# Splitting the per-edge row gathers between the Pool and SP queues: tail rows of five tiles per even group instead of whole tiles

A Trainium2 kernel in raw Bass, reviewed for correctness before it was run.

## The reference

~~~python
import numpy as np
import jax
import jax.numpy as jnp
def _softmax(x, axis=-1):
    return jax.nn.softmax(x, axis=axis)
def _gelu(x):
    return jax.nn.gelu(x, approximate=True)
def _silu(x):
    return jax.nn.silu(x)
def _sigmoid(x):
    return jax.nn.sigmoid(x)
def _layernorm(x, axis=-1, eps=1e-05):
    m = jnp.mean(x, axis=axis, keepdims=True)
    v = jnp.var(x, axis=axis, keepdims=True)
    return (x - m) / jnp.sqrt(v + eps)
def _scatter_add(tgt, idx, src, axis=0):
    return tgt.at[idx].add(src)
def _segment_sum(src, seg, n):
    return jax.ops.segment_sum(src, seg, n)
kernel_name = 'mk_gnn_preln_d1_gnn_r8_3d1fe4'
def setup_inputs(seed: int=0):
    np.random.seed(seed)
    _w = jnp.asarray
    def _rec_inputs():
        import jax
        import jax.numpy as jnp
        _gk = jax.random.key(seed)
        x = -0.0002117 + 1 * jax.random.normal(jax.random.fold_in(_gk, 1), (12500, 256), jnp.float32)
        src = jax.random.randint(jax.random.fold_in(_gk, 2), (200000,), 0, 12500, jnp.int32)
        dst = jax.random.randint(jax.random.fold_in(_gk, 3), (200000,), 0, 12500, jnp.int32)
        _o = jnp.argsort(dst, stable=True)
        src = src[_o]
        dst = dst[_o]
        return (x, src, dst)
    x, src, dst = _rec_inputs()
    def _L0_gnn_setup():
        import jax, jax.numpy as jnp
        import numpy as np
        N = 12500
        D = 256
        E = 37500
        BN_EPS = 1e-05
        def _batchnorm(x, gamma, beta):
            mean = jnp.mean(x, axis=0)
            var = jnp.var(x, axis=0)
            return (x - mean) * jax.lax.rsqrt(var + BN_EPS) * gamma + beta
        key = jax.random.key(seed)
        ks = jax.random.split(key, 8)
        h = jax.random.normal(ks[0], (N, D), dtype=jnp.float32)
        edge_index = jax.random.randint(ks[1], (2, E), 0, N, dtype=jnp.int64)
        W1 = jax.random.normal(ks[2], (D, 2 * D), dtype=jnp.float32) / np.sqrt(D)
        b1 = jnp.zeros((2 * D,), dtype=jnp.float32)
        g1 = jnp.ones((2 * D,), dtype=jnp.float32)
        bt1 = jnp.zeros((2 * D,), dtype=jnp.float32)
        W2 = jax.random.normal(ks[3], (2 * D, D), dtype=jnp.float32) / np.sqrt(2 * D)
        b2 = jnp.zeros((D,), dtype=jnp.float32)
        g2 = jnp.ones((D,), dtype=jnp.float32)
        bt2 = jnp.zeros((D,), dtype=jnp.float32)
        eps_gin = jnp.zeros((), dtype=jnp.float32)
        return {'h': h, 'edge_index': edge_index, 'W1': W1, 'b1': b1, 'g1': g1, 'bt1': bt1, 'W2': W2, 'b2': b2, 'g2': g2, 'bt2': bt2, 'eps_gin': eps_gin}
    _L0_gnn_all = _L0_gnn_setup()
    _L0_gnn_in = {k: v for k, v in _L0_gnn_all.items() if k in ('W1', 'b1', 'g1', 'bt1', 'W2', 'b2', 'g2', 'bt2', 'eps_gin')}
    del _L0_gnn_all
    return {'x': x, 'src': src, 'dst': dst, 'L0_gnn_W1': _L0_gnn_in['W1'], 'L0_gnn_b1': _L0_gnn_in['b1'], 'L0_gnn_g1': _L0_gnn_in['g1'], 'L0_gnn_bt1': _L0_gnn_in['bt1'], 'L0_gnn_W2': _L0_gnn_in['W2'], 'L0_gnn_b2': _L0_gnn_in['b2'], 'L0_gnn_g2': _L0_gnn_in['g2'], 'L0_gnn_bt2': _L0_gnn_in['bt2'], 'L0_gnn_eps_gin': _L0_gnn_in['eps_gin']}
def reference(x, src, dst, L0_gnn_W1, L0_gnn_b1, L0_gnn_g1, L0_gnn_bt1, L0_gnn_W2, L0_gnn_b2, L0_gnn_g2, L0_gnn_bt2, L0_gnn_eps_gin):
    import jax
    import jax.numpy as jnp
    def _L0_gnn_ref(h, edge_index, W1, b1, g1, bt1, W2, b2, g2, bt2, eps_gin):
        import jax, jax.numpy as jnp
        import numpy as np
        N = 12500
        D = 256
        E = 37500
        BN_EPS = 1e-05
        def _batchnorm(x, gamma, beta):
            mean = jnp.mean(x, axis=0)
            var = jnp.var(x, axis=0)
            return (x - mean) * jax.lax.rsqrt(var + BN_EPS) * gamma + beta
        src, dst = (edge_index[0], edge_index[1])
        agg = jax.ops.segment_sum(h[src], dst, num_segments=N)
        z = (1.0 + eps_gin) * h + agg
        t = jnp.dot(z, W1) + b1
        t = jax.nn.relu(_batchnorm(t, g1, bt1))
        conv_out = jnp.dot(t, W2) + b2
        out = jax.nn.relu(_batchnorm(conv_out + h, g2, bt2))
        return out
    edge_index = jnp.stack([src, dst])
    h = jnp.maximum(_layernorm(x, axis=-1), 0.0)
    x = x + _L0_gnn_ref(h, edge_index, L0_gnn_W1, L0_gnn_b1, L0_gnn_g1, L0_gnn_bt1, L0_gnn_W2, L0_gnn_b2, L0_gnn_g2, L0_gnn_bt2, L0_gnn_eps_gin)
    return x
_drawn_inputs = setup_inputs
def setup_inputs(seed=0):
    import zlib
    import numpy as np
    out = dict(_drawn_inputs(seed))
    spreads = {'L0_gnn_b1': (0.0, 0.8),
     'L0_gnn_g1': (1.0, 0.2),
     'L0_gnn_bt1': (0.0, 0.302),
     'L0_gnn_b2': (0.0, 0.8),
     'L0_gnn_g2': (1.0, 0.2),
     'L0_gnn_bt2': (0.0, 0.1)}
    factors = {}
    for name, (base, spread) in spreads.items():
        noise = np.random.default_rng([zlib.crc32(name.encode()), seed]).standard_normal(out[name].shape)
        drawn = base * np.exp(spread * noise) if base else spread * noise
        out[name] = jnp.asarray(drawn.astype(out[name].dtype))
    for name, factor in factors.items():
        out[name] = (out[name] * factor).astype(out[name].dtype)
    return out
~~~

## The kernel before

This version passed the check below.

Parts that the change does not touch are left out, as marked.

~~~python
import concourse.bass as bass
from concourse import mybir
from contextlib import ExitStack
P = 128
D = 256
F = 512
DB, FB = D // P, F // P
GT = 8
PG = 2
SLOTS = GT * PG
RG = 4
W = 96
HALF = (W - 1) / 2
LN_EPS = BN_EPS = 1e-5
BANK = 512
Q = 4
QN = Q * P
TB = 3
XU = 8
XW = Q * D
X_FIRST = 4
X_EARLY = 16
SP_EIGHTHS = 6
ACT_EIGHTHS = 3
H_FROM = 30
H_NODES = 14
HB = 4
COPIES_FROM = H_FROM + 1
LAST = 4
HALF_G = GT // 2
ROW_BUFS = 3
PIECE = 16
AT_ONCE = 32
QUAD = 4
ROW_BYTES = 4 * D
def ceil(a, b):
    return -(-a // b)
def build(nc, x, src, dst, W1, b1, g1, bt1, W2, b2, g2, bt2, eps_gin, out):
    f32, i32 = mybir.dt.float32, mybir.dt.int32
    ALU = mybir.AluOpType
    ACT = mybir.ActivationFunctionType
    X = mybir.AxisListType.X
    N, E = x.shape[0], src.shape[0]
    NI = ceil(E, P * SLOTS)
    NT = ceil(N, P)
    assert NI == NT and NI >= 4 and N % 4 == 0 and NI * PG <= BANK
    LASTN = N - P * (NT - 1)
    NG, NE = NI * PG, NI * SLOTS
    TILES = ceil(E, P)
    assert ceil(TILES, GT) == NG
    EB = ceil(NE, P)
    FULLB = E // (P * P)
    RROWS = E // P - FULLB * P
    REDGE = E % P
    NZ = NT * P + W
    GW = max(w for w in range(1, BANK + 1) if N % w == 0)
    NW = N // GW
    NQF, NQ = N // QN, ceil(N, QN)
    TAILN = N - NQF * QN
    assert NT % Q == 2 and TAILN == P + LASTN
    ctx = ExitStack()
    with ctx:
        def sb(name, shape, dt=f32):
            return ctx.enter_context(nc.sbuf_tensor(name, shape, dt))
        def sem(name):
            return ctx.enter_context(nc.semaphore(name))
        at_dram = nc.dram_tensor("row_at", (EB, P, P), i32, kind="Internal").ap()
        x_bytes = x.rearrange("n d -> (n d)").bitcast(mybir.dt.uint8)
        h_dram = nc.dram_tensor("h_rows", (N, D), f32, kind="Internal").ap()
        h_bytes = h_dram.rearrange("n d -> (n d)").bitcast(mybir.dt.uint8)
        H_ACT = H_FROM - 1
        def eighths(q, n):
            return q * n // 8
        per_tile = P // PIECE
        sp_groups = []
        while True:
            done = ceil(8 * per_tile * (len(sp_groups) + 1), SP_EIGHTHS)
            if done > H_NODES or 2 * (done - 1) + 6 >= H_FROM:
                break
            sp_groups.append(2 * (done - 1) + 6)
        SP_X = len(sp_groups)
        while True:
            done = ceil(8 * per_tile * (len(sp_groups) - SP_X + 1), SP_EIGHTHS) + H_NODES
            if 2 * (done - 1) + 6 >= NG - 4:
                break
            sp_groups.append(2 * (done - 1) + 6)
        act_groups = []
        while True:
            done = ceil(8 * per_tile * (len(act_groups) + 1), ACT_EIGHTHS) + H_ACT
            if done - 1 + 4 >= NG - 4:
                break
            act_groups.append(done - 1 + 4)
        t_dram = nc.dram_tensor("t_T", (NQ, P, FB, QN), f32, kind="Internal").ap()
        aggT = sb("aggT", [P, DB, NZ])
        n_early, n_w1, n_sel = max(FB * NQ * 6, 384 + 2 * NG + P), DB * F, 2 * GT * W
        n_tb, n_zt = FB * QN, DB * QN
        WORK = 7 * XW
        ONCE = [n_early, n_w1, n_sel, n_tb, n_zt, D]
        MAIN = [WORK, sum(ONCE), 2 * EB * P + NE, 3 * GT * D]
        AHEAD2 = NQF - 1
        U_AT = X_EARLY * XW
        X_AFTER_T = (WORK + sum(ONCE[:3])) // XW
        TIN_AT = sum(MAIN[:3]) + GT * D
        assert TIN_AT >= U_AT + 2 * FB * QN and TIN_AT + 2 * FB * QN == sum(MAIN) and 2 * FB * QN == HB * 4 * D
        assert NQF * XW <= sum(MAIN) and AHEAD2 * 6 <= NT * P + W - N
        arena = sb("arena", [P, sum(MAIN)])
        work, once, tables, ring = (arena[:, sum(MAIN[:n]):sum(MAIN[:n + 1])] for n in range(4))
        assert WORK >= max(4 * EB * P, 3 * GT * D + 4 * D) and FB * TAILN <= EB * P and n_zt <= EB * P
        u = arena[:, U_AT:U_AT + 2 * FB * QN].rearrange("p (b f n) -> p b f n", b=2, n=QN)
        tin = arena[:, TIN_AT:sum(MAIN)].rearrange("p (b f n) -> p b f n", b=2, n=QN)
        st2 = aggT[:, :, N:N + AHEAD2 * 6]
        rows = [a.rearrange("p (k d) -> p k d", d=D) for a in
                (ring[:, 0:GT * D], ring[:, GT * D:2 * GT * D], work[:, 0:GT * D], work[:, GT * D:2 * GT * D],
                 work[:, 2 * GT * D:3 * GT * D])]
        hb = [a[:, n * 4 * D:(n + 1) * 4 * D].rearrange("p (j d) -> p j d", d=D) for a in
              (ring[:, 2 * GT * D:3 * GT * D], work[:, 2 * GT * D:3 * GT * D]) for n in (0, 1)]
        quads = [ring[:, 2 * GT * D + n * QUAD * D:2 * GT * D + (n + 1) * QUAD * D].rearrange("p (j d) -> p j d", d=D)
                 for n in (0, 1)]
        assert (NT - H_NODES) % QUAD == 0 and 2 * QUAD == GT
        after_rows = [work[:, 3 * GT * D + n * D:3 * GT * D + (n + 1) * D] for n in range(4)]
        tab_i = [work[:, n * EB * P:(n + 1) * EB * P].bitcast(i32).rearrange("p (b e) -> p b e", e=P) for n in (0, 1)]
        tab_f = [work[:, (2 + n) * EB * P:(3 + n) * EB * P].rearrange("p (b e) -> p b e", e=P) for n in (0, 1)]
        piece = [once[:, sum(ONCE[:n]):sum(ONCE[:n + 1])] for n in range(len(ONCE))]
        spare = piece[3]
        g_row, g_h = spare[:, 0:D], spare[:, D:2 * D]
# ... lines 126 to 129 left out
        g_idx = spare[:, 1632:1633].bitcast(i32)
        src_i = tables[:, 0:EB * P].bitcast(i32)
        dst_f = tables[:, EB * P:2 * EB * P]
        rel = tables[:, 2 * EB * P:2 * EB * P + NE]
        rel_g = rel.rearrange("p (g k) -> p g k", k=GT)
        idx = sb("idx", [P, SLOTS], i32)
        base_i = sb("base_i", [1, NG], i32)
        sel = piece[2].rearrange("p (b k w) -> p b k w", b=2, w=W)
        early_ = piece[0]
        first_i = early_[0:SLOTS, 0:P].bitcast(i32)
        first_f = early_[0:SLOTS, P:2 * P]
        row0 = early_[:, 2 * P:3 * P]
        base_f = early_[:, 384:384 + NG]
        sched = early_[:, 384 + NG:384 + 2 * NG].bitcast(i32)
        iota_w = sb("iota_w", [P, W])
        ident = sb("ident", [P, P])
        prm = early_[0:18, 384 + 2 * NG:384 + 2 * NG + P]
        prmT = sb("prmT", [P, 18])
        b1T, g1T, bt1T = prmT[:, 0:4], prmT[:, 4:8], prmT[:, 8:12]
# ... lines 149 to 152 left out
        flag = sb("flag", [1, 1], i32)
        st = sb("st", [P, 2, GT, 6])
        mv = sb("mv", [P, 2, GT, 2])
        nb = sb("nb", [P, 2, GT])
        pst = sb("pst", [P, 4, 6])
        pmv = sb("pmv", [P, 2, 4, 2])
        pnb = sb("pnb", [P, 2, 4])
        xt = (piece[5], after_rows[2])
        xst = sb("xst", [P, 6])
        xmv = sb("xmv", [P, 2])
        xnb = sb("xnb", [P, 1])
        hx = after_rows[3]
        zt = [a.rearrange("p (f n) -> p f n", n=QN) for a in (piece[4], tables[:, EB * P:EB * P + n_zt])]
        tb = piece[3].rearrange("p (f n) -> p f n", n=QN)
        tb_last = tables[:, 0:FB * TAILN].rearrange("p (f n) -> p f n", n=TAILN)
        win_sb = [a[0:W, :] for a in after_rows[0:2]]
        W1s = piece[1].rearrange("p (k n) -> p k n", n=F)
        assert COPIES_FROM % 2 == 1 and COPIES_FROM > max(H_ACT, 2 * H_NODES + 2, NQ + 2)
        W2s = sb("W2s", [P, FB, D])
        st1 = piece[0][:, 0:FB * NQ * 6].rearrange("p (f s) -> p f s", f=FB)
        x_tail = aggT[:, :, 0:QN]
        rl = [W2s.rearrange("p f d -> p (f d)").rearrange("p (f n) -> p f n", n=QN),
              sb("rl_odd", [P, DB, QN])]
        last1 = sb("last1", [P, FB, 15])
        last2 = sb("last2", [P, DB, 3 + 6 * (NQ - AHEAD2)])
        rl_odd = rl[1].rearrange("p f n -> p (f n)")
        sp_rows = [rl_odd[:, b * D:(b + 1) * D] for b in range(ROW_BUFS)]
        sp_at = [rl_odd[0:1, ROW_BUFS * D + b * P:ROW_BUFS * D + (b + 1) * P].bitcast(i32) for b in (0, 1)]
        w2_early = W2s.rearrange("p f d -> p (f d)")
        act_rows = [w2_early[:, b * D:(b + 1) * D] for b in range(ROW_BUFS)]
        act_at = [w2_early[0:1, ROW_BUFS * D + b * P:ROW_BUFS * D + (b + 1) * P].bitcast(i32) for b in (0, 1)]
        mv1 = sb("mv1", [P, FB, 2])
        sc1 = sb("sc1", [P, FB])
        sh1 = sb("sh1", [P, FB])
        tmp1 = sb("tmp1", [P, FB])
        mv2 = sb("mv2", [P, DB, 2])
        sc2 = sb("sc2", [P, DB])
        sh2 = sb("sh2", [P, DB])
        tmp2 = sb("tmp2", [P, DB])
        ps = ctx.enter_context(nc.psum_tensor("ps", [P, 8, BANK], f32))
        win_ps = [ps[0:W, b, 0:D] for b in (0, 1)]
        winT_ps = ps[:, 2, 0:DB * W].rearrange("p (f w) -> p f w", w=W)
        hT_ps, hT_last = (a.rearrange("p (f n) -> p f n", n=P) for a in (ps[:, 3, 0:D], ps[:, 7, P:P + D]))
        t_ps = [ps[:, 4 + b, :] for b in range(TB)]
        tr_ps = [[ps[:, 2 + b, :] for b in (0, 1)], [ps[:, 4 + b, :] for b in (0, 1)]]
        misc_ps = ps[:, 6, :]
        base_ps = ps[:, 1, 0:NG]
        zero_ps = ps[:, 0, :].rearrange("p (f n) -> p f n", f=DB)
        prm_ps = ps[:, 5, P:P + 18]
# ... lines 202 to 215 left out
        s_idx0, s_idx = sem("s_idx0"), sem("s_idx")
        s_rows = [sem(f"s_rows{r}") for r in range(RG)]
        s_half = [[sem(f"s_half{g}_{h}") for h in (0, 1)] for g in range(LAST)]
        s_sprows = [sem(f"s_sprows{b}") for b in range(ROW_BUFS)]
        s_actrows = [sem(f"s_actrows{b}") for b in range(ROW_BUFS)]
        s_actat = [sem(f"s_actat{b}") for b in (0, 1)]
        s_spat = [sem(f"s_spat{b}") for b in (0, 1)]
        s_at, s_atd = sem("s_at"), sem("s_atd")
        s_pl = [sem(f"s_pl{b}") for b in range(HB)]
        s_hd = [sem(f"s_hd{b}") for b in range(HB)]
        s_pbn, s_pmv, s_psd, s_prs, s_pst, s_pn = (sem(n) for n in ("s_pbn", "s_pmv", "s_psd", "s_prs", "s_pst", "s_pn"))
        s_bn, s_mv, s_sd, s_rstd, s_st, s_h, s_sel, s_agg, s_add = (
            sem(n) for n in ("s_bn", "s_mv", "s_sd", "s_rstd", "s_st", "s_h", "s_sel", "s_agg", "s_add"))
        s_xt = [sem("s_xt_even"), sem("s_xt_odd")]
        s_quad = [sem("s_quad_even"), sem("s_quad_odd")]
        s_ev, s_wT = sem("s_ev"), sem("s_wT")
        s_xbn, s_xmv, s_xsd, s_xrs, s_xst, s_hx, s_hT, s_hTc, s_zt, s_t, s_tb, s_tst, s_td = (
            sem(n) for n in ("s_xbn", "s_xmv", "s_xsd", "s_xrs", "s_xst", "s_hx", "s_hT", "s_hTc", "s_zt",
                             "s_t", "s_tb", "s_tst", "s_td"))
        s_td_full, s_td_tail = sem("s_td_full"), sem("s_td_tail")
        s_part1, s_part2 = sem("s_part1"), sem("s_part2")
        s_bn1, s_bn2, s_root1, s_root2 = sem("s_bn1"), sem("s_bn2"), sem("s_root1"), sem("s_root2")
        s_tin = [sem(f"s_tin{b}") for b in range(2)]
        s_u, s_c, s_y, s_yst = sem("s_u"), sem("s_c"), sem("s_y"), sem("s_yst")
        s_x = [sem(f"s_x{b}") for b in range(XU)]
        s_o = sem("s_o")
        s_rl, s_oT, s_sum = sem("s_rl"), sem("s_oT"), sem("s_sum")
        NTR = ceil(EB, 4)
        ZW = D
        ZV = 20 * ZW
        ZA = [ZV, ZV + NZ // 4, ZV + NZ * 5 // 12, NZ]
        def wait_apart(eng, s, value):
            eng.wait_ge(s, value)
            eng.sem_inc(s_apart, 1)
        def sp_tile(g, k):
            return g in sp_groups and k == GT - 1
        def act_tile(g, k):
            return g in act_groups and k == GT - 2
        def half_rows(g, k):
            return s_half[g - NG + LAST][k // HALF_G]
        def pool_tiles(g):
            return sum(not sp_tile(g, k) and not act_tile(g, k) for k in range(tiles_of(g)))
        def slot(g):
            return 4 if g % RG == 1 and g >= H_FROM else g % RG
        def rows_of(g, k):
            if sp_tile(g, k):
                return sp_rows[sp_groups.index(g) % ROW_BUFS]
            if act_tile(g, k):
                return act_rows[act_groups.index(g) % ROW_BUFS]
            return rows[slot(g)][:, k, :]
        def row_pieces(first, end, tiles):
            return [divmod(n, P // PIECE) for n in range(first, min(end, tiles * P // PIECE))]
        def batch_rows(b):
            return P if b < NQF else TAILN // 4
        def batch_parts(b):
            return row_parts(batch_rows(b))
        def batch_count(b):
            return 16 * sum(len(batch_parts(j)) for j in range(b % HB, b + 1, HB))
        def batch_nodes(a, b, first, end):
            return a[b * QN + 4 * first:b * QN + 4 * end, :].rearrange("(p j) d -> p j d", j=4)
        NQUAD = (NT - H_NODES) // QUAD
        def quad_count(k):
            return 16 * (k // 2 + 1 + (k == NQUAD - 1))
        def quad_tile(c):
            k, j = divmod(c - H_NODES, QUAD)
            return quads[k % 2][:, j, :]
        def wait_h(eng):
            for b in range(NQ - HB, NQ):
                wait_apart(eng, s_hd[b % HB], batch_count(b))
        def wait_rows(eng, g):
            eng.wait_ge(s_rows[g % RG], 16 * sum(pool_tiles(j) for j in range(g % RG, g + 1, RG)))
            if g in sp_groups:
                j = sp_groups.index(g)
                eng.wait_ge(s_sprows[j % ROW_BUFS], 16 * P * (j // ROW_BUFS + 1))
            if g in act_groups:
                j = act_groups.index(g)
                eng.wait_ge(s_actrows[j % ROW_BUFS], 16 * P * (j // ROW_BUFS + 1))
        def tiles_of(g):
            return min(GT, TILES - g * GT)
        TAB_LOADS = 16 * (bool(FULLB) + bool(RROWS) + bool(REDGE))
        def at_least(i, least):
            return not isinstance(i, int) or i >= least
        def over(eng, first, n, body):
            for i in range(min(first, n)):
                body(i)
            if n > first:
                with eng.Fori(first, n) as i:
                    body(i)
        def chunks(eng, un, n_full, body, tail):
            rounds = n_full // un
            def round_(r):
                for k in range(un):
                    body(r * un + k, k, r)
            if rounds:
                over(eng, 1, rounds, round_)
            for q in range(rounds * un, n_full):
                body(q, q % un, q // un)
# ... lines 313 to 318 left out
        def last_order(i):
            return (NQF, TAILN // 4) if i == 0 else (i - 1, P)
        def row_parts(rows_):
            return [(0, rows_)] if rows_ % 16 == 0 else [(0, rows_ // 16 * 16), (rows_ // 16 * 16, rows_)]
        def x_loaded(i):
            return 16 * sum(len(row_parts(last_order(j)[1])) for j in range(i % XU, i + 1, XU))
        block = ctx.enter_context(nc.Block())
        @block.sync
        def _(sp):
            sp.dma_start(idx[:, 0:1], src[0:P].rearrange("(p e) -> p e", e=1)).then_inc(s_idx0, 16)
            sp.dma_start(first_i, src[0:SLOTS * P].rearrange("(t e) -> t e", e=P)).then_inc(s_first, 16)
            if FULLB:
# ... lines 331 to 334 left out
            for n, a in ((1, dst), (0, src)):
                at = FULLB * P * P
                if RROWS:
                    sp.dma_start(tab_i[n][0:RROWS, FULLB, :], a[at:at + RROWS * P].rearrange("(p e) -> p e", e=P)
                                 ).then_inc(s_tab[n], 16)
                if REDGE:
                    at += RROWS * P
                    sp.dma_start(tab_i[n][RROWS:RROWS + 1, FULLB, 0:REDGE], a[at:E].rearrange("(p e) -> p e", p=1)
                                 ).then_inc(s_tab[n], 16)
            r = 0
# ... lines 345 to 352 left out
            def load_node_tile(c, n=P):
                if c == 1:
                    sp.wait_ge(s_add, 1)
                if c >= 2:
                    sp.wait_ge(s_hx, c - 1)
                sp.dma_start(xt[c % 2][0:n, :], x[bass.ds(c * P, n), :]).then_inc(s_xt[c % 2], 16)
            def load_quad(k):
                if k >= 2:
                    sp.wait_ge(s_hT, H_NODES + QUAD * (k - 1))
                first = H_NODES + QUAD * k
                n = QUAD if k < NQUAD - 1 else QUAD - 1
                sp.dma_start(quads[k % 2][:, 0:n, :],
                             h_dram[first * P:(first + n) * P, :].rearrange("(j p) d -> p j d", p=P)
                             ).then_inc(s_quad[k % 2], 16)
                if n < QUAD:
                    sp.dma_start(quad_tile(NT - 1)[0:LASTN, :], h_dram[N - LASTN:N, :]).then_inc(s_quad[k % 2], 16)
            def store_t(q):
                sp.wait_ge(s_tb, FB * (q + 1))
                if q < NQF:
                    sp.dma_start(t_dram[q, :, :, :], tb[:, :, :]).then_inc(s_td if q < NQF - 1 else s_td_full, 16)
                else:
                    sp.dma_start(t_dram[q, :, :, 0:TAILN], tb_last[:, :, :]).then_inc(s_td_tail, 16)
            def load_x(i):
                k, r = i % XU, i // XU
                if r:
                    sp.wait_ge(s_x[k], x_loaded(i - XU))
                q, n = last_order(i)
                for a, b in row_parts(n):
                    sp.dma_start(x_place(i)[a:b, :, :],
                                 x[q * QN + 4 * a:q * QN + 4 * b, :].rearrange("(p b k) d -> p b (k d)", b=2, k=2)
                                 ).then_inc(s_x[k], 16)
            def load_at(j):
                b, p = divmod(sp_groups[j] * GT + GT - 1, P)
                sp.dma_start(sp_at[j % 2], at_dram[b, p:p + 1, :]).then_inc(s_spat[j % 2], 16)
            row_regs = []
            def load_rows(j, m):
                if m == 0:
                    if j + 1 < len(sp_groups):
                        load_at(j + 1)
                    if j >= ROW_BUFS:
                        sp.wait_ge(s_agg, sp_groups[j - ROW_BUFS] + 1)
                    sp.wait_ge(s_spat[j % 2], 16 * (j // 2 + 1))
                if m * PIECE % AT_ONCE == 0:
                    regs = [sp.alloc_register(f"row{j}_{m}_{k}") for k in range(AT_ONCE)]
                    sp.reg_load(regs, sp_at[j % 2][0:1, m * PIECE:m * PIECE + AT_ONCE])
                    row_regs.extend(regs)
                for k in range(PIECE):
                    e = m * PIECE + k
                    reg = row_regs.pop(0)
                    at = sp.snap(reg, donate=True, min_val=0, max_val=(N - 1) * ROW_BYTES)
                    a = x_bytes if j < SP_X else h_bytes
                    sp.dma_start(sp_rows[j % ROW_BUFS][e:e + 1, :].bitcast(mybir.dt.uint8),
                                 a[bass.ds(at, ROW_BYTES)].rearrange("(p e) -> p e", p=1)
                                 ).then_inc(s_sprows[j % ROW_BUFS], 16)
                    sp.free_register(reg)
            sp.wait_ge(s_at, 1)
            sp.dma_start(at_dram.rearrange("b p e -> p b e"), tab_i[0]).then_inc(s_atd, 16)
            def pieces_of_pass(c):
                if c < H_NODES:
                    return row_pieces(eighths(SP_EIGHTHS, c), eighths(SP_EIGHTHS, c + 1), SP_X)
                c -= H_NODES
                return [(SP_X + j, m) for j, m in row_pieces(eighths(SP_EIGHTHS, c), eighths(SP_EIGHTHS, c + 1),
                                                            len(sp_groups) - SP_X)]
            def load_t(q, k, r, n=QN):
                if at_least(q, 2):
                    sp.wait_ge(s_u, FB * (q - 1))
                sp.dma_start(tin[:, k % 2, :, 0:n],
                             t_dram[bass.ds(q, 1), :, :, 0:n].rearrange("c p f n -> p (c f) n")
                             ).then_inc(s_tin[k % 2], 16)
            T_AHEAD = 2
            for c in range(NT):
                if c == NT - 1:
                    store_t(NQF - 2)
                if c < H_NODES:
                    load_node_tile(c)
                elif c == H_NODES:
                    wait_h(sp)
                    load_quad(0)
                    load_quad(1)
                elif (c - H_NODES) % QUAD == 2 and (c - H_NODES) // QUAD + 2 < NQUAD + 1:
                    k = (c - H_NODES) // QUAD + 1
                    if k >= 2:
                        load_quad(k)
                if 2 * Q < c < NT - 1 and c % Q == 1:
                    q = (c - 2 * Q - 1) // Q
                    if q == NQF - 3:
                        sp.wait_ge(s_td, 16 * q)
                        load_t(0, 0, 0)
                    store_t(q)
                if c == 0:
                    sp.wait_ge(s_trc[0], NTR)
                    sp.wait_ge(s_trc[1], NTR)
                    for b in (2, 3):
                        sp.dma_start(hb[b], batch_nodes(x, b, 0, P)).then_inc(s_pl[b], 16)
                    sp.wait_ge(s_atd, 16)
                    load_at(0)
                for j, m in pieces_of_pass(c):
                    load_rows(j, m)
            sp.wait_ge(s_agg, act_groups[-1] + 1)
            sp.dma_start(W2s[:, :, :], W2.rearrange("(k p) n -> p k n", p=P)).then_inc(s_w, 16)
            sp.wait_ge(s_add, NG)
            sp.wait_ge(s_hT, NT)
            load_t(1, 1, 0)
            store_t(NQF - 1)
            for q in range(X_FIRST):
                load_x(q)
            store_t(NQF)
            sp.wait_ge(s_td, 16 * (NQF - 1))
            sp.wait_ge(s_bn1, 1)
            for q in range(NQF):
                if q == NQF - 1:
                    sp.wait_ge(s_td_full, 16)
                if q >= T_AHEAD:
                    load_t(q, q, 0)
                if X_FIRST + q == X_AFTER_T:
                    sp.wait_ge(s_td_full, 16)
# ... lines 469 to 474 left out
            at_u = U_AT // XW
            in_1, in_0 = ceil(TIN_AT + FB * QN, XW), (U_AT + 2 * FB * QN) // XW
            for m, end, s, v in ((in_1, NQF, s_u, FB * (last[1] + 1)),
                                 (in_0, in_1, s_u, FB * (last[0] + 1)),
# ... lines 479 to 494 left out
            for b in (0, 1):
                sp.wait_ge(s_sum, NQ + b)
                sp.dma_start(out[q * QN:q * QN + 4 * n, :].rearrange("(p b k) d -> p b (k d)", b=2, k=2)[:, b, :],
                             x_place(NQ - 1)[:, b, :]).then_inc(s_o, 16)
            sp.wait_ge(s_o, 16 * (2 + sum(len(row_parts(last_order(i)[1])) for i in range(NQ - 1))))
        @block.gpsimd
        def _(pool):
            nc.gpsimd.memset(tab_i[0][:, EB - 1, :], 0).then_inc(s_pad, 1)
            nc.gpsimd.memset(tab_i[1][:, EB - 1, :], N).then_inc(s_pad, 1)
            nc.gpsimd.memset(ident[:, :], 0.0).then_inc(s_ident, 1)
            pool.wait_ge(s_ident, 1)
            nc.gpsimd.affine_select(out=ident[:, :], in_=ident[:, :], compare_op=ALU.not_equal, fill=1.0, base=0,
                                    pattern=[[-1, P]], channel_multiplier=1).then_inc(s_ident, 1)
            nc.gpsimd.iota(sched, pattern=[[P, NI], [0, PG]], base=-P,
                           channel_multiplier=0).then_inc(s_iota, 1)
            nc.gpsimd.iota(iota_w[:, :], pattern=[[1, W]], base=0, channel_multiplier=0,
                           allow_small_or_imprecise_dtypes=True).then_inc(s_iota, 1)
            def gather(g):
                if g == PG:
                    pool.wait_ge(s_trc[1], NTR)
                    wait_apart(pool, s_trc[0], NTR)
                    wait_apart(pool, s_atd, 16)
                if g >= RG:
                    wait_apart(pool, s_agg, g - RG + 1)
                if g == H_FROM:
                    wait_h(pool)
                for k in range(tiles_of(g)):
                    if sp_tile(g, k) or act_tile(g, k):
                        continue
                    t = g * GT + k
                    if t == 0:
                        wait_apart(pool, s_idx0, 16)
                    if t == 1:
                        wait_apart(pool, s_idx, 1)
                    at = idx[:, t:t + 1] if g < PG else src_i[:, t:t + 1]
                    nc.gpsimd.indirect_dma_start(
                        out=rows[slot(g)][:, k, :], out_offset=None, in_=(x if g < H_FROM else h_dram)[:, :],
                        in_offset=bass.IndirectOffsetOnAxis(ap=at, axis=0)
                        ).then_inc(s_rows[g % RG] if g < NG - LAST else half_rows(g, k), 16)
            for g in range(RG):
                gather(g)
            pool.wait_ge(s_flag, 1)
            ok = pool.value_load(flag[0:1, 0:1], min_val=0, max_val=1)
            with pool.If(ok < 1):
                nc.gpsimd.iota(g_iota, pattern=[[1, GW]], base=0, channel_multiplier=0,
                               allow_small_or_imprecise_dtypes=True).then_inc(s_iota, 1)
                with pool.Fori(0, TILES) as t:
                    wait_apart(pool, s_gi, t + 1)
                    nc.gpsimd.indirect_dma_start(
                        out=g_row, out_offset=None, in_=x[:, :],
                        in_offset=bass.IndirectOffsetOnAxis(ap=g_idx, axis=0)).then_inc(s_gr, 16)
            for g in range(RG, NG):
                gather(g)
        @block.vector
        def _(dve):
            V = nc.vector
# ... lines 551 to 559 left out
            def scale_and_shift(mean, std, shift, s_root, s_inv, s_done, v):
# ... lines 561 to 563 left out
                V.scalar_tensor_tensor(shift, mean, -1.0, std, ALU.mult, ALU.mult).then_inc(s_done, 1)
            done = [0]
            def own(instruction):
                done[0] += 1
                instruction.then_inc(s_par, 1)
                dve.wait_ge(s_par, done[0])
            def zero(first, end):
                for n in range(first, end):
# ... lines 572 to 579 left out
            dve.wait_ge(s_firstT, 1)
            V.tensor_copy(idx[:, 1:SLOTS], misc_ps[:, 1:SLOTS]).then_inc(s_idx, 1)
            zero(2, 8)
            dve.wait_ge(s_tab[1], TAB_LOADS)
# ... lines 584 to 588 left out
            def statistics(g):
                n = tiles_of(g)
                wait_rows(dve, g)
                partial_moments([rows_of(g, k) for k in range(n)], [st[:, g % 2, k, :] for k in range(n)],
# ... lines 593 to 609 left out
            def selection(g):
                if g >= 2:
                    dve.wait_ge(s_agg, g - 1)
                V.tensor_tensor(sel[:, g % 2, :, :],
                                rel[:, g * GT:(g + 1) * GT].unsqueeze(2).to_broadcast([P, GT, W]),
                                iota_ps.unsqueeze(1).to_broadcast([P, GT, W]), ALU.is_equal).then_inc(s_sel, 1)
            zero(8, 20).then_inc(s_zero, 1)
            statistics(0)
# ... lines 618 to 634 left out
            own(V.tensor_reduce(flag_f[:, :], flag_ps, X, ALU.min))
            V.tensor_scalar(flag[:, :], flag_f[:, :], HALF, None, ALU.is_ge).then_inc(s_flag, 1)
            V.tensor_copy(prmT[:, :], prm_ps).then_inc(s_par, 1)
            V.tensor_scalar(eps1[:, :], eps1[:, :], 1.0, None, ALU.add).then_inc(s_par, 1)
            dve.wait_ge(s_par, done[0] + 2)
            V.tensor_copy(base_i[:, :], misc_ps[0:1, 0:NG]).then_inc(s_pre, 1)
            dve.wait_ge(s_flag, 1)
            ok = dve.value_load(flag[0:1, 0:1], min_val=0, max_val=1)
            dve.wait_ge(s_zero, 4)
            dve.wait_ge(s_pre, 2)
            with dve.If(ok < 1):
                dve.wait_ge(s_iota, 3)
                V.memset(g_nb, 0.0).then_inc(s_gd, 1)
                with dve.Fori(0, TILES) as t:
                    own = t * (4 + 2 * NW) + 1
                    dve.wait_ge(s_gd, own)
                    V.tensor_copy(g_idx, src_i[:, bass.ds(t, 1)]).then_inc(s_gi, 1)
                    V.tensor_copy(g_dst, dst_f[:, bass.ds(t, 1)]).then_inc(s_gd, 1)
                    dve.wait_ge(s_gr, 16 * t + 16)
                    V.bn_stats(g_stat, g_row).then_inc(s_gd, 1)
# ... lines 655 to 662 left out
                    with dve.Fori(0, NW) as w:
# ... lines 664 to 666 left out
                        dve.wait_ge(s_gm, n + 1)
                        V.tensor_scalar(g_dst, g_dst, float(-GW), None, ALU.add).then_inc(s_gd, 1)
                        dve.wait_ge(s_gp, n + 1)
                        z = aggT[:, :, bass.ds(w * GW, GW)]
# ... lines 671 to 698 left out
            def z_tile(c):
                n, q, at = rows_of_node_tile(c), c // Q, c % Q * P
                dve.wait_ge(s_hT, c + 1)
                dve.wait_ge(s_add, min(PG * (c + 2), NG))
                if q >= 2 and c % Q == 0:
                    dve.wait_ge(s_t, FB * (q - 1))
# ... lines 705 to 730 left out
            def as_partial(last_, blocks, chunks_, s_part):
                dve.wait_ge(s_part, blocks + 1)
                V.tensor_scalar(last_[:, :, 2], last_[:, :, 2], float(chunks_ * QN), None, ALU.mult).then_inc(s_part, 1)
            def keep_hT(c):
                n = rows_of_node_tile(c)
# ... lines 736 to 739 left out
            def keep_window(w):
                dve.wait_ge(s_agg, w + 1)
                dve.wait_ge(s_ev, w)
                dve.wait_ge(s_wT, w - 1)
# ... lines 744 to 874 left out
        def _(act):
            S = nc.scalar
# ... lines 877 to 882 left out
            act.wait_ge(s_tabf[0], 1)
            S.activation(tab_i[0], tab_f[0], ACT.Copy, scale=float(ROW_BYTES)).then_inc(s_at, 1)
            zero_step(1)
            for b in range(NTR):
                w = min(4, EB - 4 * b) * P
                act.wait_ge(s_tr[0], b + 1)
                S.copy(src_i[:, 4 * b * P:4 * b * P + w], tr_ps[0][b % 2][:, 0:w]).then_inc(s_trc[0], 1)
            def root(g):
                act.wait_ge(s_mv, g + 1)
# ... lines 892 to 895 left out
            def root_node_tile(c):
                n = rows_of_node_tile(c)
                act.wait_ge(s_xmv, c + 1)
                S.activation(xmv[0:n, 1:2], xmv[0:n, 1:2], ACT.Sqrt, bias=LN_EPS).then_inc(s_xsd, 1)
            def normalise(g, first=0, end=GT):
                if first == 0:
                    act.wait_ge(s_st, g + 1)
# ... lines 903 to 940 left out
            def keep_window(w):
                act.wait_ge(s_agg, w + 1)
                if w >= 2:
                    act.wait_ge(s_wT, w - 1)
# ... lines 945 to 959 left out
            with act.If(ok < 1):
# ... lines 961 to 965 left out
                act.wait_ge(s_gend, 1)
            def load_at(j):
                b, p = divmod(act_groups[j] * GT + GT - 2, P)
                act.dma_start(act_at[j % 2], at_dram[b, p:p + 1, :]).then_inc(s_actat[j % 2], 16)
            row_regs = []
            def load_rows(j, m):
                if m == 0:
                    if j + 1 < len(act_groups):
                        load_at(j + 1)
                    if j >= ROW_BUFS:
                        act.wait_ge(s_agg, act_groups[j - ROW_BUFS] + 1)
                    act.wait_ge(s_actat[j % 2], 16 * (j // 2 + 1))
                if m * PIECE % AT_ONCE == 0:
# ... lines 979 to 981 left out
                for k in range(PIECE):
# ... lines 983 to 985 left out
                    act.dma_start(act_rows[j % ROW_BUFS][e:e + 1, :].bitcast(mybir.dt.uint8),
                                  h_bytes[bass.ds(at, ROW_BYTES)].rearrange("(p e) -> p e", p=1)
                                  ).then_inc(s_actrows[j % ROW_BUFS], 16)
                    act.free_register(reg)
            act.wait_ge(s_atd, 16)
# ... lines 991 to 1071 left out
        def _(pe):
            T = nc.tensor
# ... lines 1074 to 1088 left out
            pe.wait_ge(s_par, 2)
            T.matmul(misc_ps[:, 0:NG], row0, dst_f[:, 0:NE:GT], start=True, stop=True).then_inc(s_base, 1)
            table(0, range(1, NTR))
            def aggregate(g):
# ... lines 1093 to 1100 left out
                for k in range(n):
                    if g >= NG - LAST and k % HALF_G == 0:
                        pe.wait_ge(half_rows(g, k), 16 * min(HALF_G, n - k))
                    last = T.matmul(win_ps[g % 2], sel[:, g % 2, k, :], rows_of(g, k),
                                    start=k == 0, stop=k == n - 1)
                last.then_inc(s_agg, 1)
            def transpose_window(w):
                pe.wait_ge(s_ev, w + 1)
# ... lines 1109 to 1113 left out
            def transpose_h(c):
# ... lines 1115 to 1123 left out
                if c == NT - 1:
                    pe.wait_ge(s_sel, NG)
                hT = hT_ps if c < NT - 1 else hT_last
                for f in range(DB):
# ... lines 1128 to 1228 left out
_INS = ["x", "src", "dst", "L0_gnn_W1", "L0_gnn_b1", "L0_gnn_g1", "L0_gnn_bt1", "L0_gnn_W2", "L0_gnn_b2",
        "L0_gnn_g2", "L0_gnn_bt2", "L0_gnn_eps_gin"]
def kernel(**inputs):
# ... lines 1232 to 1236 left out
    for name in _INS:
# ... lines 1238 to 1241 left out
        args.append(nc.dram_tensor(f"in_{name}", a.shape, mybir.dt.from_np(a.dtype), kind="ExternalInput").ap())
    out = nc.dram_tensor("out", inputs["x"].shape, mybir.dt.float32, kind="ExternalOutput").ap()
# ... lines 1244 to 1247 left out
~~~

## The change

Pool's indirect gathers are relieved by the SP queue, which until now fetched one whole 128-row tile for a few widely spaced groups. The new version has SP fetch 31 tail rows (16, 8, 4, 2 and 1) of tiles 2, 1, 0, 3 and 4 in every even group from 40 to 188. Pool's indirect DMA for those tiles stops at row `n`. SP reads byte offsets from `at_dram` into registers and writes the rows into the same `rows[slot(g)]` tile, so the separate `sp_rows` buffers disappear.

~~~diff
--- before.py
+++ after.py
@@ -19,9 +19,10 @@
 XU = 8
 XW = Q * D
 X_FIRST = 4
 X_EARLY = 16
-SP_EIGHTHS = 6
+EDGES = ((2, 112), (1, 120), (0, 124), (3, 126), (4, 127))
+EDGE_FROM = 40
 ACT_EIGHTHS = 3
 H_FROM = 30
 H_NODES = 14
 HB = 4
@@ -71,20 +72,10 @@
         H_ACT = H_FROM - 1
         def eighths(q, n):
             return q * n // 8
         per_tile = P // PIECE
-        sp_groups = []
-        while True:
-            done = ceil(8 * per_tile * (len(sp_groups) + 1), SP_EIGHTHS)
-            if done > H_NODES or 2 * (done - 1) + 6 >= H_FROM:
-                break
-            sp_groups.append(2 * (done - 1) + 6)
-        SP_X = len(sp_groups)
-        while True:
-            done = ceil(8 * per_tile * (len(sp_groups) - SP_X + 1), SP_EIGHTHS) + H_NODES
-            if 2 * (done - 1) + 6 >= NG - 4:
-                break
-            sp_groups.append(2 * (done - 1) + 6)
+        edge_groups = list(range(EDGE_FROM, NG - 6, 2))
+        EDGE_ROWS = sum(P - n for _, n in EDGES)
         act_groups = []
         while True:
             done = ceil(8 * per_tile * (len(act_groups) + 1), ACT_EIGHTHS) + H_ACT
             if done - 1 + 4 >= NG - 4:
@@ -175,9 +166,8 @@
               sb("rl_odd", [P, DB, QN])]
         last1 = sb("last1", [P, FB, 15])
         last2 = sb("last2", [P, DB, 3 + 6 * (NQ - AHEAD2)])
         rl_odd = rl[1].rearrange("p f n -> p (f n)")
-        sp_rows = [rl_odd[:, b * D:(b + 1) * D] for b in range(ROW_BUFS)]
         sp_at = [rl_odd[0:1, ROW_BUFS * D + b * P:ROW_BUFS * D + (b + 1) * P].bitcast(i32) for b in (0, 1)]
         w2_early = W2s.rearrange("p f d -> p (f d)")
         act_rows = [w2_early[:, b * D:(b + 1) * D] for b in range(ROW_BUFS)]
         act_at = [w2_early[0:1, ROW_BUFS * D + b * P:ROW_BUFS * D + (b + 1) * P].bitcast(i32) for b in (0, 1)]
@@ -246,21 +236,19 @@
         ZA = [ZV, ZV + NZ // 4, ZV + NZ * 5 // 12, NZ]
         def wait_apart(eng, s, value):
             eng.wait_ge(s, value)
             eng.sem_inc(s_apart, 1)
-        def sp_tile(g, k):
-            return g in sp_groups and k == GT - 1
+        def gathered(g, k):
+            return dict(EDGES).get(k, P) if g in edge_groups else P
         def act_tile(g, k):
             return g in act_groups and k == GT - 2
         def half_rows(g, k):
             return s_half[g - NG + LAST][k // HALF_G]
         def pool_tiles(g):
-            return sum(not sp_tile(g, k) and not act_tile(g, k) for k in range(tiles_of(g)))
+            return sum(not act_tile(g, k) for k in range(tiles_of(g)))
         def slot(g):
             return 4 if g % RG == 1 and g >= H_FROM else g % RG
         def rows_of(g, k):
-            if sp_tile(g, k):
-                return sp_rows[sp_groups.index(g) % ROW_BUFS]
             if act_tile(g, k):
                 return act_rows[act_groups.index(g) % ROW_BUFS]
             return rows[slot(g)][:, k, :]
         def row_pieces(first, end, tiles):
@@ -283,11 +271,11 @@
             for b in range(NQ - HB, NQ):
                 wait_apart(eng, s_hd[b % HB], batch_count(b))
         def wait_rows(eng, g):
             eng.wait_ge(s_rows[g % RG], 16 * sum(pool_tiles(j) for j in range(g % RG, g + 1, RG)))
-            if g in sp_groups:
-                j = sp_groups.index(g)
-                eng.wait_ge(s_sprows[j % ROW_BUFS], 16 * P * (j // ROW_BUFS + 1))
+            if g in edge_groups:
+                j = edge_groups.index(g)
+                eng.wait_ge(s_sprows[j % ROW_BUFS], 16 * EDGE_ROWS * (j // ROW_BUFS + 1))
             if g in act_groups:
                 j = act_groups.index(g)
                 eng.wait_ge(s_actrows[j % ROW_BUFS], 16 * P * (j // ROW_BUFS + 1))
         def tiles_of(g):
@@ -381,39 +369,33 @@
                     sp.dma_start(x_place(i)[a:b, :, :],
                                  x[q * QN + 4 * a:q * QN + 4 * b, :].rearrange("(p b k) d -> p b (k d)", b=2, k=2)
                                  ).then_inc(s_x[k], 16)
             def load_at(j):
-                b, p = divmod(sp_groups[j] * GT + GT - 1, P)
-                sp.dma_start(sp_at[j % 2], at_dram[b, p:p + 1, :]).then_inc(s_spat[j % 2], 16)
-            row_regs = []
-            def load_rows(j, m):
-                if m == 0:
-                    if j + 1 < len(sp_groups):
-                        load_at(j + 1)
-                    if j >= ROW_BUFS:
-                        sp.wait_ge(s_agg, sp_groups[j - ROW_BUFS] + 1)
-                    sp.wait_ge(s_spat[j % 2], 16 * (j // 2 + 1))
-                if m * PIECE % AT_ONCE == 0:
-                    regs = [sp.alloc_register(f"row{j}_{m}_{k}") for k in range(AT_ONCE)]
-                    sp.reg_load(regs, sp_at[j % 2][0:1, m * PIECE:m * PIECE + AT_ONCE])
-                    row_regs.extend(regs)
-                for k in range(PIECE):
-                    e = m * PIECE + k
-                    reg = row_regs.pop(0)
-                    at = sp.snap(reg, donate=True, min_val=0, max_val=(N - 1) * ROW_BYTES)
-                    a = x_bytes if j < SP_X else h_bytes
-                    sp.dma_start(sp_rows[j % ROW_BUFS][e:e + 1, :].bitcast(mybir.dt.uint8),
-                                 a[bass.ds(at, ROW_BYTES)].rearrange("(p e) -> p e", p=1)
-                                 ).then_inc(s_sprows[j % ROW_BUFS], 16)
+                at = 0
+                for k, n in EDGES:
+                    b, p = divmod(edge_groups[j] * GT + k, P)
+                    sp.dma_start(sp_at[j % 2][:, at:at + P - n], at_dram[b, p:p + 1, n:P]).then_inc(s_spat[j % 2], 16)
+                    at += P - n
+            def load_edges(j):
+                if j + 1 < len(edge_groups):
+                    load_at(j + 1)
+                g = edge_groups[j]
+                sp.wait_ge(s_agg, g - RG + 1)
+                sp.wait_ge(s_spat[j % 2], 16 * len(EDGES) * (j // 2 + 1))
+                regs = [sp.alloc_register(f"edge{j}_{k}") for k in range(AT_ONCE)]
+                sp.reg_load(regs, sp_at[j % 2][0:1, 0:AT_ONCE])
+                spare_regs = list(regs)
+                for k, n in EDGES:
+                    for e in range(n, P):
+                        reg = spare_regs.pop(0)
+                        at = sp.snap(reg, donate=True, min_val=0, max_val=(N - 1) * ROW_BYTES)
+                        sp.dma_start(rows[slot(g)][e:e + 1, k, :].bitcast(mybir.dt.uint8),
+                                     h_bytes[bass.ds(at, ROW_BYTES)].rearrange("(p e) -> p e", p=1)
+                                     ).then_inc(s_sprows[j % ROW_BUFS], 16)
+                for reg in regs:
                     sp.free_register(reg)
             sp.wait_ge(s_at, 1)
             sp.dma_start(at_dram.rearrange("b p e -> p b e"), tab_i[0]).then_inc(s_atd, 16)
-            def pieces_of_pass(c):
-                if c < H_NODES:
-                    return row_pieces(eighths(SP_EIGHTHS, c), eighths(SP_EIGHTHS, c + 1), SP_X)
-                c -= H_NODES
-                return [(SP_X + j, m) for j, m in row_pieces(eighths(SP_EIGHTHS, c), eighths(SP_EIGHTHS, c + 1),
-                                                            len(sp_groups) - SP_X)]
             def load_t(q, k, r, n=QN):
                 if at_least(q, 2):
                     sp.wait_ge(s_u, FB * (q - 1))
                 sp.dma_start(tin[:, k % 2, :, 0:n],
@@ -445,10 +427,10 @@
                     for b in (2, 3):
                         sp.dma_start(hb[b], batch_nodes(x, b, 0, P)).then_inc(s_pl[b], 16)
                     sp.wait_ge(s_atd, 16)
                     load_at(0)
-                for j, m in pieces_of_pass(c):
-                    load_rows(j, m)
+                if 2 * c + 6 in edge_groups:
+                    load_edges(edge_groups.index(2 * c + 6))
             sp.wait_ge(s_agg, act_groups[-1] + 1)
             sp.dma_start(W2s[:, :, :], W2.rearrange("(k p) n -> p k n", p=P)).then_inc(s_w, 16)
             sp.wait_ge(s_add, NG)
             sp.wait_ge(s_hT, NT)
@@ -518,18 +500,18 @@
                     wait_apart(pool, s_agg, g - RG + 1)
                 if g == H_FROM:
                     wait_h(pool)
                 for k in range(tiles_of(g)):
-                    if sp_tile(g, k) or act_tile(g, k):
+                    if act_tile(g, k):
                         continue
-                    t = g * GT + k
+                    t, n = g * GT + k, gathered(g, k)
                     if t == 0:
                         wait_apart(pool, s_idx0, 16)
                     if t == 1:
                         wait_apart(pool, s_idx, 1)
-                    at = idx[:, t:t + 1] if g < PG else src_i[:, t:t + 1]
+                    at = idx[0:n, t:t + 1] if g < PG else src_i[0:n, t:t + 1]
                     nc.gpsimd.indirect_dma_start(
-                        out=rows[slot(g)][:, k, :], out_offset=None, in_=(x if g < H_FROM else h_dram)[:, :],
+                        out=rows[slot(g)][0:n, k, :], out_offset=None, in_=(x if g < H_FROM else h_dram)[:, :],
                         in_offset=bass.IndirectOffsetOnAxis(ap=at, axis=0)
                         ).then_inc(s_rows[g % RG] if g < NG - LAST else half_rows(g, k), 16)
             for g in range(RG):
                 gather(g)
~~~

## The check

The check is the build for the chip, then a run in the instruction-level simulator with its race detector on. The run must end, and the outputs must be finite and agree with the reference within bounds. The ways it can end:

A. it passes
B. a data race: two accesses to the same memory (SBUF, PSUM or DRAM) that nothing orders, a PSUM bank conflict among them
C. a semaphore race: a wait that different increments can meet, or an increment or clear that is not ordered with a wait and can change what the wait sees
D. deadlock or hang: instructions wait on each other for ever, whether the build finds the cycle, the simulator stops, or the run times out
E. NaN or inf turns up in an output or on the way
F. wrong values: finite, but they differ from the reference by more than the check allows
G. a read of memory that was never written or still holds another tile's data, or an access out of bounds
H. the build refuses the kernel: no space, an operand or instruction that the hardware rules do not allow, or a check of the builder such as low-precision accumulation
I. the chip stops the program with an error

## The review, before the run

Sizes: NG = 196, NT = 98, TILES = 1563. `edge_groups` is 40, 42, … 188, which is 75 groups. `2 * c + 6 in edge_groups` holds for c = 17…91, so each group is loaded once and in order.

**Row coverage.** Pool writes `rows[slot(g)][0:n, k, :]` and SP writes `[e:e+1, k, :]` for e in n…127. The two are disjoint and together give 128 partitions. Edge tiles are k = 0–4 and the ACT tile is k = 6, so they never meet. Tile 7 returns to Pool, and `pool_tiles` counts it.

**Reuse of the slot.** Even groups use slots 0 and 2. SP waits `sp.wait_ge(s_agg, g - RG + 1)`, the same condition as Pool's gather. From group 36 on the rows come from `h_dram` already normalised, so PE is the last reader. Safe.

**Source data.** SP passes `wait_h(sp)` at c = 14, before the first edge at c = 17. `at_dram` is covered by `s_atd`. The largest tile is 188·8+4 = 1508, in range.

**`s_sprows`.** Each group adds 16·31 = 496, and the wait is `16 * EDGE_ROWS * (j // ROW_BUFS + 1)`. Load j+3 (group g+6) is issued only after aggregate(g+2), so PE has already passed the wait for g. The peak is 25·496 = 12400.

**`s_rows`.** One increment of 16 per Pool tile, whatever `n` is. The Trainium skill's DMA page says all 16 engines post on a software-generated DMA whatever its shape. The 127-row gather therefore still counts 16.

**`s_spat`.** Five DMAs give 80 per load, and the wait is `16 * len(EDGES) * (j // 2 + 1)`. `load_at(j + 2)` is issued after `load_edges(j)` has waited and read its registers, in SP order. Safe.

**Deadlock.** SP now moves in step with PE: pass c waits for aggregate(2c+2).
- Edges needed up to that group were issued by pass c−2.
- Quads: at the tightest pass (c = 19, 23, …) tiles up to c+2 are loaded. `transpose_h(c+3)` would have to precede aggregate(2c+2) to close a cycle. The `s_sel` wait on the last tile puts `transpose_h(97)` after aggregate(193), so this offset is implausible.
- `store_t(q-1)` is at pass 4q+5, behind the wait for aggregate(8q+10). The work that refills `tb` for q needs `z_tile(4q+3)`, which needs groups through 8q+9 added. It should come after what feeds aggregate(8q+10).
- `store_t` and `load_quad` ahead of a load for group 2c+6 already occurred in the passing version (c = 45, c = 24).

The PE loop is not shown, so this rests partly on inference.

**Least trusted place.** `sp.reg_load(regs, sp_at[j % 2][0:1, 0:AT_ONCE])` reads 32 words, but `load_at` writes only 31. Word 31 lies in `rl_odd`, which nothing visible writes this early. It holds the simulator's fill pattern, read as int32. The 32nd register is never snapped or used in an address; it is only freed. It can harm only if the simulator refuses the read itself. Loading `EDGE_ROWS` words would remove the doubt.

**Registers.** 32 are live, the same peak as before. They are now freed together after the loop. The offset is already in bytes on a uint8 view, so little extra register arithmetic is expected.

**Later reuse of `rl_odd`.** The last `sp_at` read is at c = 91. The final phase writes that buffer only after SP's later `load_t` transfers have fed it, so it is ordered.

**Build.** The visible code has no remaining use of `sp_groups`, `SP_X` or `sp_tile`. The bitcast of `rows[slot(g)][e:e+1, k, :]` is contiguous along D. Gathers of 112–127 partitions use matching index and output counts.

**Numerics.** The same rows reach the same partitions, so nothing changes.

Chances: A 0.74, B 0.03, C 0.02, D 0.06, E 0.01, F 0.02, G 0.07, H 0.04, I 0.01.

Forecast: A.

## The result

The version read memory that it had not written, or went out of bounds.

~~~text
RuntimeError: Attempt to read data for sbuf tensor rl_odd (id: 27) accessed memory that's partially uninitialized
~~~

## The repair

A later version passed the same check. Against the failing version:

~~~diff
--- before.py
+++ after.py
@@ -14,19 +14,19 @@
 LN_EPS = BN_EPS = 1e-5
 BANK = 512
 Q = 4
 QN = Q * P
 TB = 3
 XU = 8
 XW = Q * D
 X_FIRST = 4
 X_EARLY = 16
-EDGES = ((2, 112), (1, 120), (0, 124), (3, 126), (4, 127))
+EDGES = ((2, 112), (1, 120), (0, 124), (3, 126), (4, 127), (5, 127))
 EDGE_FROM = 40
 ACT_EIGHTHS = 3
 H_FROM = 30
 H_NODES = 14
 HB = 4
 COPIES_FROM = H_FROM + 1
 LAST = 4
 HALF_G = GT // 2
 ROW_BUFS = 3
~~~

## Why

**The fault.** One constant sets how many words are read and another sets how many are written, and they differ by one.

- The writer is `load_at`. For each `(k, n)` in `EDGES` it copies `at_dram[b, p:p + 1, n:P]` to `sp_at[j % 2][:, at:at + P - n]` and advances `at` by `P - n`. With `EDGES = ((2, 112), (1, 120), (0, 124), (3, 126), (4, 127))` the widths are 16 + 8 + 4 + 2 + 1 = 31, so words 0 to 30 are written.
- The reader is `sp.reg_load(regs, sp_at[j % 2][0:1, 0:AT_ONCE])` with `AT_ONCE = 32`, so words 0 to 31 are read.

`sp_at` is a view of partition 0 of `rl_odd`, starting at column `ROW_BUFS * D` = 768. For j = 0 the writes cover columns 768 to 798 and the read covers 768 to 799. Nothing shown writes column 799 before that.

**Order of events.** `load_at(0)` is issued in pass c = 0. The first group in `edge_groups` is 40, so `load_edges(0)` runs where 2c + 6 = 40, at c = 17. It issues `load_at(1)`, waits on `s_agg`, then waits for `s_spat[0]` to reach 16 · 5 = 80. All five copies have landed by then, so the order is correct. The semaphore counts finished copies, and no copy covers word 31.

The `reg_load` that follows reads 32 words of which 31 are written. That matches the message: tensor `rl_odd`, "partially uninitialized". The register for word 31 never forms an address; the loop pops 31 registers and the last is only freed. The simulator still refuses the read.

The earlier version could not fail this way. Its `load_at` copied all 128 words of `at_dram[b, p:p + 1, :]`, and its register loads took 32 at a time from inside them.

**The repair.** The only changed line adds `(5, 127)` to `EDGES`. The sum becomes 32, so `load_at` fills exactly the words that `reg_load` reads, in both `sp_at` buffers. This cures the fault rather than silencing the check: word 31 now holds a real offset, and the 32nd register is used to fetch row 127 of tile 5.

The dependent counts follow without further edits:
- `16 * len(EDGES) * (j // 2 + 1)` goes up in steps of 96.
- `EDGE_ROWS` becomes 32, so the `s_sprows` wait goes up in steps of 512.
- `gathered(g, 5)` returns 127, so Pool leaves that row to SP. Tile 5 is not the ACT tile, which is k = 6.

Two other repairs would remove the mismatch, both not run: allocate and load `EDGE_ROWS` registers, or let `load_at` write one word more. The shown repair still rests on the widths in `EDGES` summing to `AT_ONCE`, and no visible assert holds them together.

**What stays open.** The message names the tensor, not the instruction or column. Other readers of `rl_odd`, such as the final phase through `rl[1]`, are in lines left out. The repair adds only word 31 of each `sp_at` buffer to what is written in `rl_odd`, and that version passes, which points to this read.

## On a chip

Probably harmless on a chip: the stray word would enter a register that no address uses and that is only freed, so here only the checker objects. This rests on the code shown; nothing was run on a chip.

## The review in hindsight

The review found the exact place and the arithmetic: "reads 32 words, but `load_at` writes only 31". It named that line as least trusted, yet forecast A at 0.74 and gave G only 0.07.

The step that went wrong is "It can harm only if the simulator refuses the read itself." The condition was stated and then treated as unlikely, with nothing to support that. The sentence two before it, "It holds the simulator's fill pattern, read as int32", assumes the read goes through and asks only what the value does afterwards. That is the right question for a chip. Under this check, a register load of never-written memory is a failure in its own right, whether or not the value is used.

The printed code and ending G, "a read of memory that was never written", bore on the remaining question. Nothing visible writes column 799 of `rl_odd`, the widths in `EDGES` sum to 31, and `AT_ONCE` is 32. With no line closing the suspicion, G should have been the forecast.

The checks of slot reuse, `s_sprows`, `s_rows` and `s_spat` are not contradicted: the repair leaves those mechanisms as they are, and that version passes.

## What to carry to other kernels

When a change replaces a whole-row load by several partial copies, add up the widths written and compare the sum with the width of every read of that buffer. A fixed batch constant such as `AT_ONCE` keeps its old size when the list that feeds it does not. A satisfied semaphore wait shows that the copies have landed, not that they cover what is read. Here the simulator refused a read that included an unwritten word although the value was thrown away, so a dead value does not close the suspicion.
